# A change to a kernel

A Trainium2 kernel in raw Bass. Each change is traced through the code before it is run; then its result is given, and at the end why.

## The inputs

The reference program's inputs, by name, type and shape:

~~~text
x: float32 [8, 256, 256]
itok_B_6_14: int32 [8]
condB_dt: float32 [8]
L0_cond_ln_g: float32 [256]
L0_cond_ln_b: float32 [256]
L0_cond_subj_emb: float32 [32, 64]
L0_cond_hyp_w1: float32 [64, 128]
L0_cond_hyp_b1: float32 [128]
L0_cond_hyp_w2: float32 [128, 128]
L0_cond_hyp_b2: float32 [128]
L0_cond_sty_w1: float32 [128, 64]
L0_cond_sty_b1: float32 [64]
L0_cond_sty_w2: float32 [64, 512]
L0_cond_sty_b2: float32 [512]
L0_cond_router_w: float32 [256, 8]
L0_cond_exp_w1: float32 [8, 256, 1024]
L0_cond_exp_b1: float32 [8, 1024]
L0_cond_exp_w2: float32 [8, 1024, 256]
L0_cond_exp_b2: float32 [8, 256]
L1_cond_A_grid: float32 [2, 256, 256]
L1_cond_B_grid: float32 [3, 256, 256]
~~~

## The kernel

This version passes the check below. Parts that the changes do not touch are left out, as marked.

~~~python
from contextlib import ExitStack
import numpy as np
import concourse.bass as bass
from concourse import mybir
ALU = mybir.AluOpType
ACT = mybir.ActivationFunctionType
F32 = mybir.dt.float32
F32R = mybir.dt.float32r
BF16 = mybir.dt.bfloat16
F16 = mybir.dt.float16
I32 = mybir.dt.int32
AX_X = mybir.AxisListType.X
P = 128
NB, T, D = 8, 256, 256
N = NB * T
NJ = N // P
KD = D // P
E, FF, TOPK = 8, 1024, 2
S_SUB, SE, SH = 32, 64, 128
FB = FF // P
# ... lines 21 to 28 left out
C_IDENT = 0
C_PART = C_IDENT + P
C_BEFORE = C_PART + 2
C_LATER = C_BEFORE + P
C_SLOT = C_LATER + NJ * E
C_FRONT = C_SLOT + 2 * NS * E
# ... lines 35 to 41 stand in the diff
    return ROWS + s // 3 if s % 3 == 2 else 2 * (2 * (s // 3) + s % 3)
def cols_of_parity(s):
    return sum(width(n) for n in range(s % 2, s + 1, 2))
def stencil(n):
    d1, d2 = np.zeros((n, n)), np.zeros((n, n))
    for i in range(1, n - 1):
        d1[i, i - 1], d1[i, i + 1] = -0.5, 0.5
        d2[i, i - 1], d2[i, i], d2[i, i + 1] = 1, -2, 1
    d1[0, :3] = [-1.5, 2, -0.5]
    d1[-1, -3:] = [0.5, -2, 1.5]
    d2[0, :4] = [2, -5, 4, -1]
    d2[-1, -4:] = [-1, 4, -5, 2]
    return d1, d2
def constants():
    c = np.zeros((P, C_ALL), np.float32)
    p = np.arange(P)
    c[:, C_IDENT:C_IDENT + P] = np.eye(P)
    c[:, C_BEFORE:C_BEFORE + P] = p[:, None] < p[None, :]
    c[:, C_LATER:C_LATER + NJ * E] = np.tile(np.arange(E) > 0, NJ)
    lead = np.array([first_col(s) for s in range(NS)])
    c[:, C_SLOT:C_SLOT + NS * E] = np.repeat(lead // TB, E)
    c[:, C_SLOT + NS * E:C_SLOT + 2 * NS * E] = np.repeat(np.where(lead < ROWS, E, NC - 1 - lead), E)
# ... lines 64 to 69 stand in the diff
        c[:, C_EDGE + 8 * n:C_EDGE + 8 * n + 4] = w * m[0, :4]
        c[:, C_EDGE + 8 * n + 4:C_EDGE + 8 * n + 8] = w * m[-1, -4:]
        c[:, C_EDGE + 8 * n] += own
        c[:, C_EDGE + 8 * n + 7] += own
    return c
SMALL = {}
for _name, _rows, _cols in (("ln_g", P, KD), ("ln_b", P, KD), ("router_w", P, KD * E), ("hyp_b1", SH, 1),
                            ("hyp_b2", SH, 1), ("sty_b1", SH // 2, 1), ("sty_b2", P, 2 * D // P),
                            ("subj_emb", S_SUB, SE), ("hyp_w1", SE, SH), ("hyp_w2", SH, SH),
                            ("sty_w1", SH, SH // 2), ("sty_w2", SH // 2, 2 * D)):
# ... lines 80 to 82 left out
def pack(inputs):
# ... lines 84 to 86 left out
    for name, (rows, cols, at) in SMALL.items():
# ... lines 88 to 90 left out
        elif a.ndim == 1 and cols > 1:
            a = a.reshape(cols, P).T
        out[:rows, at:at + cols] = a.reshape(rows, cols)
    return out
def moe_then_stencil(nc, x, ids, dt, exp_w1, exp_b1, exp_w2, exp_b2, a_grid, b_grid, small, consts, out):
    h_rows = nc.dram_tensor("h_rows", (1 + N, D), F32, kind="Internal").ap()
    y_rows = nc.dram_tensor("y_rows", (TOPK * N, D), F32, kind="Internal").ap()
    ctx = ExitStack()
    with ctx:
        def sb(name, shape, dt_=F32):
            return ctx.enter_context(nc.sbuf_tensor(name, shape, dt_))
        def sem(name):
            return ctx.enter_context(nc.semaphore(name))
        psum = ctx.enter_context(nc.psum_tensor("psum", [P, 8, 512], F32))
        banks = [psum[:, i, :] for i in range(8)]
        x_sb = sb("x_sb", [P, NJ, D])
        cst = sb("cst", [P, C_ALL])
        ident = cst[:, C_IDENT:C_IDENT + P]
# ... lines 109 to 114 left out
        b2_all = sb("b2_all", [P, E, D])
        b1_all = sb("b1_all", [P, E, FB])
        grid = sb("grid", [P, 5, KD, D])
        gr = sb("gr", [P, 3, KD * D])
        dt_b = sb("dt_b", [P, NB])
# ... lines 120 to 122 left out
        with ExitStack() as phase:
            def own(name, shape, dt_=F32):
                return phase.enter_context(nc.sbuf_tensor(name, shape, dt_))
# ... lines 126 to 131 left out
            gathered = own("gathered", [P, 2, TB, D])
            y_sb = own("y_sb", [P, 2, TB, D])
# ... lines 134 to 138 left out
        with ExitStack() as phase:
            def own(name, shape, dt_=F32):
                return phase.enter_context(nc.sbuf_tensor(name, shape, dt_))
# ... lines 142 to 215 left out
        def part(name):
            rows, cols, at = SMALL[name]
            return small_sb[0:rows, at:at + cols]
        rw_sb = part("router_w").rearrange("p (k e) -> p k e", k=KD)
        emb, hw1, hw2, sw1, sw2 = (part(n) for n in ("subj_emb", "hyp_w1", "hyp_w2", "sty_w1", "sty_w2"))
        hb1, hb2, sbi1, sbi2 = (part(n) for n in ("hyp_b1", "hyp_b2", "sty_b1", "sty_b2"))
        ln_gain, ln_offset = part("ln_g"), part("ln_b")
        with ExitStack() as phase:
            def own(name, shape, dt_=F32):
# ... lines 225 to 235 stand in the diff
        sty_in = sem("sty_in")
        exp_in = sem("exp_in")
        grid_in = sem("grid_in")
        chain = sem("chain")
        half_set = sem("half_set")
# ... lines 241 to 276 left out
        src_ok, dst_ok = sem("src_ok"), sem("dst_ok")
        rows_in = [sem(f"rows_in{i}") for i in range(2)]
        y_out = [sem(f"y_out{i}") for i in range(2)]
        y_in = [[sem(f"y{c}_in{g}") for g in range(NB // 2)] for c in range(TOPK)]
# ... lines 281 to 292 stand in the diff
        out_tok = out.rearrange("b (q p) d -> p (b q) d", p=P)
        h_rows_tok = h_rows[1:1 + N, :].rearrange("(j p) d -> p j d", p=P)
        y_rows_tok = y_rows.rearrange("(c j p) d -> c p j d", c=TOPK, p=P)
        w1_of = exp_w1.rearrange("e (k p) f -> p e k f", p=P)
# ... lines 297 to 303 stand in the diff
        FIRST, ROUNDS = 4, 3
        assert NS == FIRST + TURNS * ROUNDS + 1
        def at_slot(k, m):
            return k if m is None else TURNS * m + (k - TURNS)
        def landed(k, m):
            return 16 * (k // 2 + 1) if m is None else 8 * TURNS * m + 16 * (k // 2 + 1) - 8 * TURNS
        def moved(k, m):
            per = 16 * cols_of_parity(TURNS - 1)
            return 16 * cols_of_parity(k) if m is None else per * m + 16 * cols_of_parity(k) - per
        def single(k, m):
            return k // 3 if m is None else TURNS // 3 * m + k // 3 - TURNS // 3
        def column(k, m):
            per = first_col(k + TURNS) - first_col(k)
            return first_col(k) if m is None else per * m + first_col(k) - per
        STYLE = 5
        CHUNK = 8
# ... lines 320 to 325 left out
        def _(sp):
            for i in range(4):
                sp.dma_start(x_sb[:, 4 * i:4 * i + 4, :], x_tok[:, 4 * i:4 * i + 4, :]).then_inc(x_in[i], 16)
                if i == 0:
                    sp.dma_start(small_sb[:, :], small[:, 0:SMALL_ALL]).then_inc(sty_in, 16)
            def load(dst, src, s):
                sp.dma_start(dst, src).then_inc(s, 16)
            load(cst[:, C_FRONT:C_ALL], consts[:, C_FRONT:C_ALL], grid_in)
            load(b1_all[:, :, :], small[:, SMALL_ALL:SMALL_ALL + B1_ALL].rearrange("p (e b) -> p e b", b=FB), exp_in)
            load(b2_all[:, :, :], exp_b2.rearrange("(a e) d -> a e d", a=1).partition_broadcast(P), exp_in)
            load(grid[:, 0:2, :, :], a_grid.rearrange("g (q p) d -> p g q d", p=P), grid_in)
            load(grid[:, 2:5, :, :], b_grid.rearrange("g (q p) d -> p g q d", p=P), grid_in)
            load(dt_b[:, :], dt.rearrange("(a b) -> a b", a=1).partition_broadcast(P), grid_in)
            for b in range(NB):
                sp.wait_ge(*rows_taken(b))
                for j in range(2 * b, 2 * b + 2):
                    sp.dma_start(h_rows_tok[:, j, :].rearrange("p (k n) -> p k n", k=KD),
                                 h_tok[:, j, :].rearrange("p (k n) -> p k n", k=KD)[:, :, 0:P]).then_inc(hrows_out, 16)
            def load_w1(k, m):
                s, par = at_slot(k, m), k % 2
                e = sp.value_load(e_idx[0:1, bass.DynSlice(s, 1)], min_val=0, max_val=E - 1)
                sp.wait_ge(w1_hi, s - 1)
                sp.wait_ge(w1_lo, s - 1)
                sp.dma_start(w1_raw[par].rearrange("p (k f) -> p k f", k=KD),
                             w1_of[:, bass.DynSlice(e, 1), :, :].rearrange("p e k f -> p (e k) f")
                             ).then_inc(w1_in[par], 16)
            def load_w2(k, m):
                s, par = at_slot(k, m), k % 2
                e = sp.value_load(e_idx[0:1, bass.DynSlice(s, 1)], min_val=0, max_val=E - 1)
                sp.wait_ge(w2_hi, s - 1)
                sp.wait_ge(w2_lo, s - 1)
                sp.dma_start(w2_raw[par].rearrange("p (b d) -> p b d", b=FB),
                             w2_of[:, bass.DynSlice(e, 1), :, :].rearrange("p e b d -> p (e b) d")
                             ).then_inc(w2_in[par], 16)
            sp.wait_ge(e_ok, 1)
            sp.wait_ge(back_t, NB)
            first_e = [sp.value_load(e_idx[0:1, s:s + 1], min_val=0, max_val=E - 1) for s in range(2)]
            for s in range(2):
                sp.dma_start(w1_raw[s].rearrange("p (k f) -> p k f", k=KD),
                             w1_of[:, bass.DynSlice(first_e[s], 1), :, :].rearrange("p e k f -> p (e k) f")
                             ).then_inc(w1_in[s], 16)
            sp.wait_ge(rows_in[0], moved(0, None))
            for s in range(2):
                sp.dma_start(w2_raw[s].rearrange("p (b d) -> p b d", b=FB),
# ... lines 370 to 375 left out
            with sp.Fori(1, ROUNDS + 1) as m:
# ... lines 377 to 383 left out
            sp.wait_ge(l2_done, NS)
            for par in range(2):
                sp.wait_ge(y_out[par], 16 * cols_of_parity(NS - 1 - par))
            for i in range(2):
                for c, buf in enumerate((Y1, Y2)):
                    sp.dma_start(buf[0][:, 2 * D * i:2 * D * i + 2 * D].rearrange("p (j d) -> p j d", j=2),
                                 y_rows_tok[c, :, 2 * i:2 * i + 2, :]).then_inc(y_first[c][i], 16)
            for g in range(1, NPAIR):
# ... lines 392 to 406 stand in the diff
            sp.wait_ge(hrows_out, 16 * (NJ + 1))
        @block.scalar
        def _(act):
            def load(dst, src, s):
                act.dma_start(dst, src).then_inc(s, 16)
            load(id_i[:, :], ids.rearrange("(a b) -> a b", a=1).partition_broadcast(S_SUB), sty_in)
            load(cst[:, 0:C_BEFORE], consts[:, 0:C_BEFORE], ident_in)
            load(cst[:, C_BEFORE:C_FRONT], consts[:, C_BEFORE:C_FRONT], cst_in)
            load(h_rows[0:1, :], x[0, 0:1, :], hrows_out)
            act.wait_ge(half_set, 1)
            act.activation(warm[:, :], half[:, :], ACT.Copy)
            def style(i):
                act.wait_ge(sty_pe, i + 1)
                if i == 0:
                    last = act.activation(se_t[:, :], banks[1][0:SE, 0:NB], ACT.Copy)
                elif i == 1:
                    last = act.activation(hy1[:, :], banks[1][:, 8:8 + NB], ACT.Relu, bias=hb1[:, 0:1])
                elif i == 2:
                    last = act.activation(hy2[:, :], banks[1][:, 16:16 + NB], ACT.Identity, bias=hb2[:, 0:1])
                elif i == 3:
                    last = act.activation(sy1[:, :], banks[1][0:SH // 2, 24:24 + NB], ACT.Relu, bias=sbi1[:, 0:1])
                else:
                    for c in range(4):
                        last = act.activation(sty[:, c, :], banks[1][:, 32 + 8 * c:40 + 8 * c], ACT.Identity,
                                              bias=sbi2[:, c:c + 1])
                last.then_inc(sty_act, 1)
            def front(b):
                act.wait_ge(fwd_t, b + 1)
                for k in range(KD):
                    last = act.activation(h_pre[:, k, T * b:T * b + T], banks[4 + b % 2][:, T * k:T * k + T],
                                          ACT.Identity, bias=ln_offset[:, k:k + 1], scale=ln_gain[:, k:k + 1])
                last.then_inc(pre_ok, 1)
            def styled(b):
                act.wait_ge(aff_ok, b + 1)
                for k in range(KD):
                    last = act.activation(hT[:, k, T * b:T * b + T], h_pre[:, k, T * b:T * b + T], ACT.Identity,
                                          bias=aff_b[:, b, k:k + 1], scale=aff_a[:, b, k:k + 1])
# ... lines 444 to 454 left out
            act.activation(gexp[:, :, :], gabs[:, :, :], ACT.Exp, scale=-1.0).then_inc(sty_act, 1)
# ... lines 456 to 469 left out
            def split_w1(k, m, first=False):
# ... lines 471 to 474 left out
                act.activation(w_split[:, 0, par, 0, :], w1_raw[par], ACT.Copy).then_inc(w1_hi, 1)
            def split_w2(k, m):
# ... lines 477 to 480 left out
                act.activation(w_split[:, 1, par, 0, :], w2_raw[par], ACT.Copy).then_inc(w2_hi, 1)
            def split_h(k, m):
# ... lines 483 to 486 left out
                act.activation(slot_h[:, par, 0, :, 0:n],
                               banks[7 if k == 1 else 6].rearrange("p (k n) -> p k n", k=KD)[:, :, 0:n],
                               ACT.Copy).then_inc(h_hi, 1)
            def relus(k, m, bank):
# ... lines 491 to 494 left out
                for i in range(2):
                    blk = 2 * bank + i
                    bias = b1_cur[:, par, blk:blk + 1]
                    if width(k) == 1:
                        last = act.activation(relu[:, bank, i, P:ST], banks[bank][:, ST * i + P:ST * i + ST],
                                              ACT.Identity, bias=bias)
                    else:
                        last = act.activation(relu[:, bank, i, :], banks[bank][:, ST * i:ST * i + ST],
                                              ACT.Relu, bias=bias)
                last.then_inc(part_ok if width(k) == 1 else relu_ok, 1)
            def high(k, m, bank):
# ... lines 506 to 509 left out
                act.activation(hid[:, par, 0, 2 * bank:2 * bank + 2, 0:n], relu[:, bank, :, 0:n],
                               ACT.Relu if width(k) == 1 else ACT.Copy).then_inc(hid_hi, 1)
            def step(k, m, last_slot=False):
                s, par = at_slot(k, m), k % 2
                e = act.value_load(e_idx[0:1, bass.DynSlice(s, 1)], min_val=0, max_val=E - 1)
                act.activation(b1_cur[:, par, :],
                               b1_all[:, bass.DynSlice(e, 1), :].rearrange("p e b -> p (e b)"),
                               ACT.Copy).then_inc(b1_ok, 1)
                if k == 0:
                    split_w2(k, m)
                elif not last_slot:
# ... lines 521 to 547 left out
            def relu_out(g):
                act.wait_ge(t_mm, g + 1)
                if g >= 2:
                    act.wait_ge(out_dma[g % 2], 16 * (g // 2))
                act.activation(OUT[g % 2].rearrange("p (i q d) -> p q i d", i=2, q=2),
                               psum[:, 2 * (g % 2):2 * (g % 2) + 2, :].rearrange("p q (i d) -> p q i d", i=2),
                               ACT.Relu).then_inc(t_relu, 1)
            act.wait_ge(grids_ok, 1)
# ... lines 556 to 565 stand in the diff
                                          bias=ones8[:, 0:1], scale=dt_n[:, 2 * g + i:2 * g + i + 1])
                last.then_inc(t_keep, 1)
            def gated(g):
                for c, y in enumerate((Y1, Y2)):
                    act.wait_ge(y_in[c][g], 16)
                    for j in range(4):
                        yj = y[g][:, D * j:D * j + D]
                        last = act.activation(yj, yj, ACT.Copy, scale=gates[:, c, 4 * g + j:4 * g + j + 1])
                    last.then_inc(t_gated, 1)
# ... lines 575 to 582 stand in the diff
                    elif g == 0:
                        act.wait_ge(t_f, 1)
                    elif g == 1:
# ... lines 586 to 594 stand in the diff
                    keep(g + 1)
                if g < NPAIR - 2:
# ... lines 597 to 609 stand in the diff
            pool.wait_ge(half_set, 1)
            def number(out, pattern, base=0, by_partition=0):
                pool.iota(out, pattern=pattern, base=base, channel_multiplier=by_partition,
                          allow_small_or_imprecise_dtypes=True).then_inc(iota_ok, 1)
            for i in range(NB + 3):
# ... lines 615 to 628 left out
            pool.tensor_tensor(e_cmp[:, :, :, :],
                               cst[0:1, C_SLOT:C_SLOT + 2 * NS * E].rearrange("p (c s e) -> p c s e", c=2, e=E),
                               t_off[0:1, :, :].rearrange("p c (a e) -> p c a e", a=1).broadcast_to([1, 2, NS, E]),
                               ALU.subtract).then_inc(e_link, 1)
# ... lines 633 to 636 left out
            pool.tensor_tensor(e_cmp[:, 0, :, :], e_cmp[:, 0, :, :], e_cmp[:, 1, :, :], ALU.mult).then_inc(e_link, 1)
# ... lines 638 to 673 left out
            def plus(g, c):
# ... lines 675 to 677 left out
                pool.tensor_tensor(field(g), field(g), (Y1, Y2)[c][g], ALU.add).then_inc(t_f_pool, 1)
            def add_y1(g):
                pool.wait_ge(t_gated, 2 * g - 1)
                pool.dma_start(field(g), Y1[g], accum_op=ALU.add).then_inc(y1_added[g], 16)
            def add_y2(g):
                pool.wait_ge(t_gated, 2 * g)
# ... lines 684 to 702 stand in the diff
            center(1)
            add_y2(2)
# ... lines 705 to 714 stand in the diff
                if i == 0:
                    pe.wait_ge(sty_in, 32)
                    pe.wait_ge(sty_dve, 1)
                    last = pe.matmul(banks[1][0:SE, 0:NB], emb[:, :], oh_s[:, :], start=True, stop=True)
                else:
                    pe.wait_ge(sty_act, i)
                if i == 1:
                    last = pe.matmul(banks[1][:, 8:8 + NB], hw1[:, :], se_t[:, :], start=True, stop=True)
                elif i == 2:
                    last = pe.matmul(banks[1][:, 16:16 + NB], hw2[:, :], hy1[:, :], start=True, stop=True)
                elif i == 3:
                    last = pe.matmul(banks[1][0:SH // 2, 24:24 + NB], sw1[:, :], hy2[:, :], start=True, stop=True)
                elif i == 4:
                    for c in range(4):
                        last = pe.matmul(banks[1][:, 32 + 8 * c:40 + 8 * c], sw2[:, P * c:P * c + P], sy1[:, :],
# ... lines 730 to 732 left out
            def forward(b):
# ... lines 734 to 736 left out
                for k in range(KD):
                    for q in range(2):
                        last = pe.transpose(banks[4 + b % 2][:, T * k + P * q:T * k + P * q + P],
                                            z[:, (2 * b + q) % 4, P * k:P * k + P], ident)
                last.then_inc(fwd_t, 1)
            def back(b):
# ... lines 743 to 745 left out
                for q in range(2):
                    for k in range(KD):
                        last = pe.matmul(banks[rows_bank(b) + q][:, P * k:P * k + P + E],
                                         hT[:, k, T * b + P * q:T * b + P * q + P], eye_rw[:, k, :],
                                         start=(k == 0), stop=(k == KD - 1), skip_group_check=True)
# ... lines 751 to 768 left out
            rank = banks[2][:, 0:(NJ + 1) * E]
# ... lines 770 to 775 left out
            for t in range(TOPK * NJ):
                if t % CHUNK == 0:
                    pe.wait_ge(ohrow_ok, t // CHUNK + 1)
                last = pe.matmul(banks[1][:, 128:128 + NC], oh_row[:, :, t], tok[:, :, t],
                                 start=(t == 0), stop=(t == TOPK * NJ - 1))
            last.then_inc(perm_mm, 1)
            def turn(k, m):
# ... lines 783 to 788 left out
                for d in range(KD):
                    for t in range(width(k)):
                        last = pe.transpose(banks[bank][:, ST * d + P * t:ST * d + P * t + P],
                                            gathered[:, par, t, P * d:P * d + P], ident)
                last.then_inc(tr_done, 1)
            PARTS = ((0, 0), (0, 1), (1, 0))
            def layer1(j, m):
# ... lines 796 to 800 left out
                for blk in range(FB):
# ... lines 802 to 807 left out
                    if width(j) == 1:
                        both = banks[bank][:, ST * (blk % 2):ST * (blk % 2) + ST].rearrange("p (h n) -> p h n", h=2)
                        for k in range(KD):
                            at = (k * FB + blk) * P
                            pe.matmul(both, w_split[:, 0, par, 0, at:at + P], slot_h[:, par, :, k, 0:P],
                                      start=(k == 0), stop=False)
                            last = pe.matmul(both[:, 0, :], w_split[:, 0, par, 1, at:at + P], slot_h[:, par, 0, k, 0:P],
                                             start=False, stop=(k == KD - 1))
                    for k in range(KD if width(j) == TB else 0):
                        for w, h in PARTS:
                            at = (k * FB + blk) * P
                            last = pe.matmul(banks[bank][:, ST * (blk % 2):ST * (blk % 2) + rows],
                                             w_split[:, 0, par, w, at:at + P], slot_h[:, par, h, k, 0:rows],
# ... lines 821 to 824 left out
            def layer2(k, m, halves=False):
# ... lines 826 to 831 left out
                for t in range(width(k)):
# ... lines 833 to 837 left out
                    for blk in range(FB):
                        for h, w in PARTS:
                            last = pe.matmul(banks[bank][:, D * t:D * t + D],
                                             hid[:, par, h, blk, P * t:P * t + P],
                                             w_split[:, 1, par, w, D * blk:D * blk + D],
# ... lines 843 to 852 left out
            layer1(0, None)
            for k in range(FIRST):
                step(k, None)
            with pe.Fori(1, ROUNDS + 1) as m:
# ... lines 857 to 896 stand in the diff
            def link(ins):
                steps[0] += 1
                ins.then_inc(chain, 1)
                dve.wait_ge(chain, steps[0])
            def chained(ins):
                steps[0] += 1
                ins.then_inc(chain, 1)
            link(dve.memset(ones8[:, :], 1.0))
            def front(i, tokens=True, channels=True):
# ... lines 906 to 915 left out
                if tokens and 0 <= b < NB:
# ... lines 917 to 919 left out
                    for j in range(2 * b, 2 * b + 2):
                        norm = dve.tensor_scalar(z[:, j % 4, :], x_sb[:, j, :], mv1[:, j, 0:1], rs1[:, j:j + 1],
                                                 ALU.subtract, ALU.mult)
                    norm.then_inc(z_ok, 1)
                if do_aff:
                    dve.wait_ge(rs2_ok, b1)
                    last = dve.tensor_tensor(aff_a[:, b0:b1, :], rs2[:, b0:b1, :],
                                             gam[:, :, b0:b1].rearrange("p k b -> p b k"), ALU.mult)
                if do_chan:
                    dve.wait_ge(pre_ok, chan + 1)
                    for k in range(KD):
                        last = dve.bn_stats(st2[:, chan, k, :], h_pre[:, k, T * chan:T * chan + T])
# ... lines 932 to 937 left out
                if do_aff:
                    last = dve.tensor_tensor(aff_m[:, b0:b1, :], mv2[:, b0:b1, :, 0], aff_a[:, b0:b1, :], ALU.mult)
# ... lines 940 to 943 left out
                if do_tok:
                    dve.tensor_scalar(var1[:, 2 * i:2 * i + 2], mv1[:, 2 * i:2 * i + 2, 1], 1e-5, None,
                                      ALU.add).then_inc(var1_ok, 1)
                if do_chan:
                    dve.tensor_scalar(var2[:, chan, :], mv2[:, chan, :, 1], 1e-8, None, ALU.add).then_inc(var2_ok, 1)
                if do_aff:
                    dve.tensor_tensor(aff_b[:, b0:b1, :], sty[:, KD:2 * KD, b0:b1].rearrange("p k b -> p b k"),
                                      aff_m[:, b0:b1, :], ALU.subtract).then_inc(aff_ok, b1 - b0)
            def rows(b):
                dve.wait_ge(back_t, b + 1)
                at = rows_bank(b)
                link(dve.tensor_copy(h_tok[:, 2 * b:2 * b + 2, 0:KD * P + E], psum[:, at:at + 2, 0:KD * P + E]))
# ... lines 956 to 1000 left out
            dve.tensor_tensor(m_bf[:, 0:NJ, :], oh[:, 0, :, :], oh[:, 1, :, :], ALU.add).then_inc(m_ok, 1)
            dve.tensor_tensor(gap[:, :], mx[:, 1, :], mx[:, 0, :], ALU.subtract).then_inc(gap_ok, 1)
# ... lines 1003 to 1046 left out
            dve.tensor_tensor(tok[:, :, :], oh_col[:, :, :], by_tile(token_of[:, :], NC),
                              ALU.mult).then_inc(tok_ok, 1)
            dve.wait_ge(chain, steps[0])
            dve.tensor_copy(e_idx[:, :], e_sum[:, :]).then_inc(e_ok, 1)
            for n in range(TC // CHUNK):
                at = slice(CHUNK * n, CHUNK * n + CHUNK)
# ... lines 1053 to 1062 left out
            row_read(src_cur[:, :, :].rearrange("p s t -> p (s t)"), slice(0, 2 * TB)).then_inc(src_ok, 2)
# ... lines 1064 to 1071 left out
            def source(k, m):
                s, par, w = at_slot(k, m), k % 2, width(k)
                dve.wait_ge(rows_in[par], moved(k - 2, m))
                at = column(k, m)
                dve.tensor_copy(src_cur[:, par, 0:w], src_i[:, bass.DynSlice(at, w)]).then_inc(src_ok, 1)
            def low_w1(k, m):
                s, par = at_slot(k, m), k % 2
                dve.wait_ge(w1_hi, s + 1)
                dve.tensor_tensor(w_split[:, 0, par, 1, :], w1_raw[par], w_split[:, 0, par, 0, :].bitcast(F32),
                                  ALU.subtract).then_inc(w1_lo, 1)
            def low_w2(k, m):
                s, par = at_slot(k, m), k % 2
                dve.wait_ge(w2_hi, s + 1)
                dve.tensor_tensor(w_split[:, 1, par, 1, :], w2_raw[par], w_split[:, 1, par, 0, :].bitcast(F32),
                                  ALU.subtract).then_inc(w2_lo, 1)
            def low_h(k, m):
                s, par, n = at_slot(k, m), k % 2, P * width(k)
                dve.wait_ge(h_hi, s + 1)
                dve.tensor_tensor(slot_h[:, par, 1, :, 0:n],
                                  banks[7 if k == 1 else 6].rearrange("p (k n) -> p k n", k=KD)[:, :, 0:n],
                                  slot_h[:, par, 0, :, 0:n].bitcast(F32), ALU.subtract).then_inc(h_lo, 1)
            def add_halves(k, m, bank):
                dve.wait_ge(part_ok, BANKS * single(k, m) + bank + 1)
                dve.tensor_tensor(relu[:, bank, :, 0:P], banks[bank].rearrange("p (i n) -> p i n", i=2)[:, :, 0:P],
                                  relu[:, bank, :, P:ST], ALU.add).then_inc(relu_ok, 1)
            def low_hid(k, m, bank):
                s, par, n = at_slot(k, m), k % 2, P * width(k)
                dve.wait_ge(hid_hi, BANKS * s + bank + 1)
                if width(k) == 1:
                    dve.scalar_tensor_tensor(out=hid[:, par, 1, 2 * bank:2 * bank + 2, 0:n], in0=relu[:, bank, :, 0:n],
                                             scalar=0.0, in1=hid[:, par, 0, 2 * bank:2 * bank + 2, 0:n].bitcast(F32),
                                             op0=ALU.max, op1=ALU.subtract).then_inc(hid_lo, 1)
                    return
                dve.tensor_tensor(hid[:, par, 1, 2 * bank:2 * bank + 2, 0:n], relu[:, bank, :, 0:n],
                                  hid[:, par, 0, 2 * bank:2 * bank + 2, 0:n].bitcast(F32),
                                  ALU.subtract).then_inc(hid_lo, 1)
            def finish(k, m, halves=False):
# ... lines 1109 to 1112 left out
                at = column(k, m)
                dve.tensor_copy(dst_cur[:, par, 0:w], dst_i[:, bass.DynSlice(at, w)]).then_inc(dst_ok, 1)
                y = banks[4 + par].rearrange("p (t d) -> p t d", t=TB)
                t0 = 0
                if halves:
                    dve.wait_ge(l2_half, 1)
                    dve.tensor_tensor(y_sb[:, par, 0:1, :], y[:, 0:1, :], b2_all[:, bass.DynSlice(e, 1), :],
                                      ALU.add).then_inc(y_half, 1)
                    y, t0 = banks[5 - par].rearrange("p (t d) -> p t d", t=TB), 1
                dve.wait_ge(l2_done, s + 1)
                dve.tensor_tensor(y_sb[:, par, t0:w, :], y[:, t0:w, :],
                                  b2_all[:, bass.DynSlice(e, 1), :].broadcast_to([P, w - t0, D]),
                                  ALU.add).then_inc(y_ok, 1)
# ... lines 1126 to 1165 left out
            dve.wait_ge(grid_in, 64)
            A0, A1, B0, B1, B2 = (grid[:, n, :, :].rearrange("p q d -> p (q d)") for n in range(5))
            dve.tensor_scalar(dt_n[:, :], dt_b[:, :], -1.0, None, ALU.mult)
            dve.tensor_tensor(gr[:, 0, :], B1, A1, ALU.subtract)
            dve.tensor_tensor(gr[:, 1, :], B1, A1, ALU.add)
            ew = cst[:, C_EDGE:C_EDGE + 24].rearrange("p (n c) -> p n c", n=3)
            for at, cols in ((slice(0, 4), slice(0, 4)), (slice(4, 8), slice(D - 4, D))):
                for n, gi, dst in ((0, 3, edge_w[:, 0, 0:KD, at]), (1, 1, edge_t[:, :, at]),
                                   (2, 4, edge_w[:, 1, 0:KD, at])):
                    last = dve.tensor_tensor(dst, grid[:, gi, :, cols], ew[:, n:n + 1, at].broadcast_to([P, KD, 4]),
                                             ALU.mult)
            link(last)
            link(dve.tensor_tensor(edge_w[:, 0, 0:KD, :], edge_w[:, 0, 0:KD, :], edge_t[:, :, :], ALU.add))
            dve.tensor_copy(edge_w[:, :, KD:2 * KD, :], edge_w[:, :, 0:KD, :])
            dve.tensor_scalar(gr[:, 2, :], B2, 0.5, None, ALU.mult)
            dve.tensor_scalar(gr[:, 0:2, :], gr[:, 0:2, :], 0.5, None, ALU.mult).then_inc(grids_ok, 1)
# ... lines 1182 to 1188 left out
            def edge_cols(v):
                ends = v.rearrange("p r (s c) -> p r s c", c=4)
                return ends[:, :, 0:D // 4:D // 4 - 1, :]
            def add_up():
                for i in range(2):
                    for c, y, dst in ((0, Y1, F0), (1, Y2, FV)):
                        dve.wait_ge(y_first[c][i], 16)
                        for j in range(2 * i, 2 * i + 2):
                            at = slice(D * j, D * j + D)
                            last = dve.scalar_tensor_tensor(
                                out=dst[0][:, at], in0=y[0][:, at], scalar=gates[:, c, j:j + 1],
                                in1=x_sb[:, j, :] if c == 0 else F0[0][:, at], op0=ALU.mult, op1=ALU.add)
# ... lines 1201 to 1203 left out
                        last.then_inc(t_first, 1)
                last.then_inc(t_f, 1)
            def wide(v):
                return v.rearrange("p (i n) -> p i n", i=2)
            def over(v):
# ... lines 1209 to 1263 stand in the diff
    import concourse.bacc as _bacc
    from concourse.bass_utils import run_bass_kernel_spmd as _run
    nc = _bacc.Bacc("TRN2", target_bir_lowering=False, num_devices=1)
    arrays, args = {}, []
    given = {name: np.ascontiguousarray(inputs[name]) for name in _INS}
# ... lines 1269 to 1271 left out
    args.append(nc.dram_tensor("out_0_dram", (NB, T, D), F32, kind="ExternalOutput").ap())
# ... lines 1273 to 1275 left out
~~~

## The check

Each version is built for the chip and then run in the instruction-level simulator with its race detector on. The run must end, and the outputs must be finite and agree with the reference within bounds. A version can fail by a data race, a semaphore race, a deadlock, NaN or inf, wrong values, a read of memory that it has not written, or a refusal by the build. The simulator fills memory that was never written with NaN and refuses most reads of bytes that still belong to an earlier tile. The race detector takes semaphore waits and drains, with what follows from them, as order. Queue order serves between TensorE's matmuls and transposes, except in the row-tile case below; on another engine it does not order a compute instruction's write after an earlier compute instruction's read, whatever the distance. It also counts as data races, when nothing orders them, two engines on one PSUM bank and 32-partition quadrant, reads included; two matmuls from different row tiles of one tiling mode into one bank and quadrant; and two Pool instructions in which different Q7 cores both read or both write the same 16 partitions, the cores being counted from each operand's start partition. A wait on an engine's compute instruction covers its earlier compute instructions. Most reads of SBUF or PSUM bytes last written under another tensor's name are refused, padding included.

## Change 1, to the kernel above

~~~diff
--- before.py
+++ after.py
@@ -35,7 +35,8 @@
 C_D1 = C_FRONT
 C_D2 = C_D1 + KD * T
 C_EDGE = C_D2 + KD * T
-C_ALL = C_EDGE + 24
+C_NEXT = C_EDGE + 24
+C_ALL = C_NEXT + KD * P
 def width(s):
     return 1 if s % 3 == 2 else TB
 def first_col(s):
@@ -64,6 +65,10 @@
     c[:, C_PART] = p
     c[:, C_PART + 1] = p + 1
     d1, d2 = stencil(T)
+    for q in range(KD):
+        row, other = (P - 1, P) if q == 0 else (P, P - 1)
+        for n, m in enumerate((0.5 * d2, d1)):
+            c[2 * q + n, C_NEXT + P * q + row % P] = m[row, other]
     c[:, C_D1:C_D1 + KD * T] = d1.T.reshape(KD, P, T).transpose(1, 0, 2).reshape(P, -1)
     c[:, C_D2:C_D2 + KD * T] = 0.5 * d2.T.reshape(KD, P, T).transpose(1, 0, 2).reshape(P, -1)
     for n, (m, w, own) in enumerate(((d2, 0.5, 1.0), (d1, -1.0, 0.0), (d1, 1.0, 0.0))):
@@ -225,11 +230,13 @@
                 return phase.enter_context(nc.sbuf_tensor(name, shape, dt_))
             Y1, Y2 = ([own(f"{n}_{g}", [P, 4 * D])[:, :] for g in range(NB // 2)] for n in ("t_y1", "t_y2"))
             F0, FV = ([own(f"{n}_0", [P, 4 * D])[:, :]] for n in ("t_f0", "t_f"))
-            GG, GF, PA, PB, CC, U1, U2, PP, PQ, SM, OUT = (
+            GG, GF, PA, PB, CC, U1, U2, PP, OUT = (
                 [own(f"{n}_{par}", [P, 4 * D])[:, :] for par in range(2)]
-                for n in ("t_keep", "t_kept", "t_a0f", "t_b2f", "t_d1b2f",
-                          "t_u1", "t_b0f", "t_pf", "t_qf", "t_cols", "t_out"))
+                for n in ("t_keep", "t_kept", "t_a0f", "t_b2f", "t_d1b2f", "t_u1", "t_b0f", "t_pf", "t_out"))
+            PQ = own("t_qf", [P, 4 * D])[:, :]
+            NEXT = [own(f"t_next_{par}", [P, 2 * D]) for par in range(2)]
             FD = [psum[:, 4 + 2 * par:6 + 2 * par, :].rearrange("p b n -> p (b n)") for par in range(2)]
+            SUM = [psum[:, 2 * par:2 * par + 2, :].rearrange("p q (i d) -> p i q d", i=2) for par in range(2)]
             edge_p = own("edge_p", [P, 2, 2, 4, 2, 4])
         x_in = [sem(f"x_in{i}") for i in range(4)]
         ident_in, cst_in = sem("ident_in"), sem("cst_in")
@@ -281,12 +288,15 @@
         y_first = [[sem(f"y{c}_first{i}") for i in range(2)] for c in range(TOPK)]
         t_first = sem("t_first")
         t_f, t_u2 = sem("t_f"), sem("t_u2")
-        t_u1, t_s, t_gf, t_mm, t_relu = (sem(n) for n in ("t_u1", "t_s", "t_gf", "t_mm", "t_relu"))
+        t_u1, t_s, t_mm, t_relu = (sem(n) for n in ("t_u1", "t_s", "t_mm", "t_relu"))
+        t_open, t_seed = sem("t_open"), sem("t_seed")
+        next_clear, ends_clear = sem("next_clear"), sem("ends_clear")
+        next_in = [sem(f"next_in{par}") for par in range(2)]
         y1_added = {g: sem(f"y1_added{g}") for g in range(2, NB // 2)}
         y2_added = {g: sem(f"y2_added{g}") for g in range(2, NB // 2)}
         t_keep, t_fd, t_gated = sem("t_keep"), sem("t_fd"), sem("t_gated")
         t_f_pool = sem("t_f_pool")
-        t_gf_pool, t_s_pool = sem("t_gf_pool"), sem("t_s_pool")
+        t_gf_pool = sem("t_gf_pool")
         out_dma = [sem(f"out_dma{i}") for i in range(3)]
         grids_ok = sem("grids_ok")
         x_tok = x.rearrange("b (q p) d -> p (b q) d", p=P)
@@ -297,7 +307,7 @@
         w2_of = exp_w2.rearrange("e (b p) d -> p e b d", b=FB)
         block = ctx.enter_context(nc.Block())
         NPAIR = NB // 2
-        MERGED = (1, NPAIR - 1)
+        LAST = NPAIR - 1
         def field(g):
             return FV[0] if g == 0 else x_sb[:, 4 * g:4 * g + 4, :].rearrange("p j d -> p (j d)")
         TURNS = 6
@@ -392,15 +402,30 @@
                 for c, buf in enumerate((Y1, Y2)):
                     sp.dma_start(buf[g].rearrange("p (j d) -> p j d", j=4),
                                  y_rows_tok[c, :, 4 * g:4 * g + 4, :]).then_inc(y_in[c][g], 16)
-            for g in range(NPAIR - 1):
+            def rows_next(g):
+                par = g % 2
+                if g >= 2:
+                    sp.wait_ge(t_mm, g - 1)
+                else:
+                    sp.wait_ge(next_clear, par + 1)
+                for n, (u, ready) in enumerate(((U2, t_u2), (U1, t_u1))):
+                    sp.wait_ge(ready, g + 1)
+                    for q, row in ((0, 0), (1, P - 1)):
+                        sp.dma_start(NEXT[par][2 * q + n:2 * q + n + 1, :].rearrange("p (i d) -> p i d", i=2),
+                                     u[par][row:row + 1, :].rearrange("p (i q d) -> p i q d", i=2, q=KD)[:, :, 1 - q, :]
+                                     ).then_inc(next_in[par], 16)
+            rows_next(0)
+            for g in range(LAST):
+                if g + 1 < LAST:
+                    rows_next(g + 1)
                 sp.wait_ge(t_relu, g + 1)
                 sp.dma_start(out_tok[:, 4 * g:4 * g + 4, :],
                              OUT[g % 2].rearrange("p (j d) -> p j d", j=4)).then_inc(out_dma[g % 2], 16)
-            g = NPAIR - 1
-            for q in range(2):
-                sp.wait_ge(t_relu, NPAIR + q)
-                sp.dma_start(out_tok[:, 4 * g + q:4 * g + 4:2, :],
-                             OUT[g % 2].rearrange("p (i q d) -> p q i d", i=2, q=2)[:, q]).then_inc(out_dma[2], 16)
+            for i in range(2):
+                sp.wait_ge(t_relu, NPAIR + i)
+                sp.dma_start(out_tok[:, 4 * LAST + 2 * i:4 * LAST + 2 * i + 2, :],
+                             OUT[LAST % 2][:, 512 * i:512 * i + 512].rearrange("p (q d) -> p q d", q=2)
+                             ).then_inc(out_dma[2], 16)
             sp.wait_ge(out_dma[0], 16 * (NPAIR // 2))
             sp.wait_ge(out_dma[1], 16 * (NPAIR // 2 - 1))
             sp.wait_ge(out_dma[2], 32)
@@ -556,10 +581,8 @@
             act.wait_ge(l2_done, NS)
             act.wait_ge(y_ok, NS)
             def keep(g):
-                if g == 2:
-                    act.wait_ge(t_gf, 1)
-                elif g > 2:
-                    act.wait_ge(t_gf_pool, g - 2)
+                if g >= 2:
+                    act.wait_ge(t_gf_pool, g - 1)
                 for i in range(2):
                     last = act.activation(GG[g % 2][:, 512 * i:512 * i + 512],
                                           grid[:, 3, :, :].rearrange("p q d -> p (q d)"), ACT.Identity,
@@ -575,8 +598,7 @@
             keep(0)
             for g in range(NPAIR):
                 if g >= 2:
-                    act.wait_ge(t_s, g - 1)
-                    act.wait_ge(t_u2, g - 1)
+                    act.wait_ge(t_u1, g - 1)
                 for i in range(2):
                     if g == 0 and i == 0:
                         act.wait_ge(t_first, 1)
@@ -586,9 +608,8 @@
                         act.wait_ge(t_f_pool, 2)
                     else:
                         act.wait_ge(y2_added[g], 16)
-                    last = act.activation(FD[g % 2][:, 512 * i:512 * i + 512], field(g)[:, 512 * i:512 * i + 512],
-                                          ACT.Copy, scale=dt_b[:, 2 * g + i:2 * g + i + 1])
-                last.then_inc(t_fd, 1)
+                    act.activation(FD[g % 2][:, 512 * i:512 * i + 512], field(g)[:, 512 * i:512 * i + 512],
+                                          ACT.Copy, scale=dt_b[:, 2 * g + i:2 * g + i + 1]).then_inc(t_fd, 1)
                 if g == 0:
                     gated(1)
                 if g < NPAIR - 1:
@@ -597,13 +618,12 @@
                     gated(g + 2)
                 if g >= 1:
                     relu_out(g - 1)
-            for q in range(2):
-                act.wait_ge(t_mm, NPAIR + q)
-                if q == 0:
-                    act.wait_ge(out_dma[(NPAIR - 1) % 2], 16 * ((NPAIR - 1) // 2))
-                act.activation(OUT[(NPAIR - 1) % 2].rearrange("p (i q d) -> p q i d", i=2, q=2)[:, q],
-                               banks[2 * ((NPAIR - 1) % 2) + q].rearrange("p (i d) -> p i d", i=2),
-                               ACT.Relu).then_inc(t_relu, 1)
+            for i in range(2):
+                act.wait_ge(t_mm, NPAIR + i)
+                if i == 0:
+                    act.wait_ge(out_dma[LAST % 2], 16 * (LAST // 2))
+                act.activation(OUT[LAST % 2][:, 512 * i:512 * i + 512].rearrange("p (q d) -> p q d", q=2),
+                               SUM[LAST % 2][:, i], ACT.Relu).then_inc(t_relu, 1)
         @block.gpsimd
         def _(pool):
             pool.memset(half[:, :], -0.5).then_inc(half_set, 1)
@@ -684,19 +704,22 @@
                 pool.wait_ge(y1_added[g], 16)
                 pool.dma_start(field(g), Y2[g], accum_op=ALU.add).then_inc(y2_added[g], 16)
             def center(g):
-                if g == 1:
+                if g == 0:
+                    pool.wait_ge(t_f, 1)
+                elif g == 1:
                     pool.wait_ge(t_f_pool, 2)
                 else:
                     pool.wait_ge(y2_added[g], 16)
                 pool.wait_ge(t_keep, g + 1)
-                pool.wait_ge(t_u1, g)
-                if g == 2:
-                    pool.wait_ge(t_mm, 1)
+                if g >= 1:
+                    pool.wait_ge(t_u1, g)
+                if g >= 2:
+                    pool.wait_ge(t_mm, g - 1)
                 pool.tensor_tensor(GF[g % 2], GG[g % 2], field(g), ALU.mult).then_inc(t_gf_pool, 1)
-            def merge(g):
-                pool.wait_ge(t_s, g + 1)
-                pool.wait_ge(t_gf_pool, g)
-                pool.tensor_tensor(SM[g % 2], SM[g % 2], GF[g % 2], ALU.add).then_inc(t_s_pool, 1)
+            for par in range(2):
+                pool.memset(NEXT[par][:, :], 0.0).then_inc(next_clear, 1)
+            pool.memset(PQ.rearrange("p (r d) -> p r d", d=D)[:, :, 0:D:D - 1], 0.0).then_inc(ends_clear, 1)
+            center(0)
             plus(1, 0)
             plus(1, 1)
             add_y1(2)
@@ -705,10 +728,7 @@
             add_y1(3)
             center(2)
             add_y2(3)
-            merge(1)
-            pool.wait_ge(t_s_pool, 1)
             center(3)
-            merge(2)
         @block.tensor
         def _(pe):
             def style(i):
@@ -857,40 +877,55 @@
                 for k in range(FIRST, FIRST + TURNS):
                     step(k, m)
             layer2(NS - 1, None, halves=True)
-            def rows_mm(g, q, w, v, k, start=False, stop=False):
+            pe.wait_ge(grid_in, 64)
+            pe.wait_ge(y_first[0][0], 16)
+            for par in range(2):
+                for q in range(2):
+                    last = pe.matmul(banks[2 * par + q], ident, cst[:, C_D1:C_D1 + KD * T], start=True, stop=False,
+                                     skip_group_check=True)
+                last.then_inc(t_open, 1)
+            def rows_mm(g, q, w, v, k, i=None):
                 v = v.rearrange("p (i q d) -> p q i d", i=2, q=2)
-                return pe.matmul(banks[2 * (g % 2) + q].rearrange("p (i d) -> p i d", i=2), w, v[:, k, :, :],
-                                 start=start, stop=stop)
-            def along_rows(g, col, u, start=False):
+                out = banks[2 * (g % 2) + q].rearrange("p (i d) -> p i d", i=2)
+                if i is not None:
+                    return pe.matmul(out[:, i, :], w, v[:, k, i, :], start=False, stop=False, skip_group_check=True)
+                return pe.matmul(out, w, v[:, k, :, :], start=False, stop=False, skip_group_check=True)
+            def own_rows(g, col, u):
+                for q in range(2):
+                    at = col + T * q + P * q
+                    rows_mm(g, q, cst[:, at:at + P], u[g % 2], q)
+            def all_rows(g, col, u, i=None):
                 for q in range(2):
                     for k in range(2):
                         at = col + T * k + P * q
-                        rows_mm(g, q, cst[:, at:at + P], u[g % 2], k, start=start and k == 0)
-            def columns(g):
-                if MERGED[0] <= g < MERGED[1]:
-                    pe.wait_ge(t_s_pool, g)
-                else:
+                        last = rows_mm(g, q, cst[:, at:at + P], u[g % 2], k, i)
+                return last
+            def next_rows(g):
+                pe.wait_ge(next_in[g % 2], 64 * (g // 2 + 1))
+                for q in range(2):
+                    last = pe.matmul(banks[2 * (g % 2) + q], cst[:, C_NEXT + P * q:C_NEXT + P * q + P],
+                                     NEXT[g % 2][:, :], start=False, stop=False, skip_group_check=True)
+                last.then_inc(t_mm, 1)
+            def added(g, v):
+                for q in range(2):
+                    rows_mm(g, q, ident, v[g % 2], q)
+            for g in range(NPAIR):
+                pe.wait_ge(t_seed, g + 1)
+                if g < LAST:
                     pe.wait_ge(t_s, g + 1)
-                for q in range(2):
-                    last = rows_mm(g, q, ident, SM[g % 2], q, stop=True)
-                    if g == NPAIR - 1 or q == 1:
-                        last.then_inc(t_mm, 1)
-            for g in range(NPAIR):
-                if g >= 2:
-                    pe.wait_ge(t_relu, g - 1)
-                if g in (0, NPAIR - 1):
-                    pe.wait_ge(*((t_gf, 1) if g == 0 else (t_gf_pool, g)))
-                    for q in range(2):
-                        rows_mm(g, q, ident, GF[g % 2], q, start=True)
+                    added(g, PP)
                 pe.wait_ge(t_u2, g + 1)
-                along_rows(g, C_D2, U2, start=(MERGED[0] <= g < MERGED[1]))
-                if g >= 2:
-                    columns(g - 1)
-                pe.wait_ge(t_u1, g + 1)
-                along_rows(g, C_D1, U1)
-                if g == 0:
-                    columns(g)
-            columns(NPAIR - 1)
+                (own_rows if g < LAST else all_rows)(g, C_D2, U2)
+                if g >= 1:
+                    next_rows(g - 1)
+                pe.wait_ge(t_gf_pool, g + 1)
+                added(g, GF)
+                if g < LAST:
+                    pe.wait_ge(t_u1, g + 1)
+                    own_rows(g, C_D1, U1)
+            for i in range(2):
+                pe.wait_ge(t_u1, NPAIR + i)
+                all_rows(LAST, C_D1, U1, i).then_inc(t_mm, 1)
         @block.vector
         def _(dve):
             steps = [0]
@@ -1209,55 +1244,59 @@
                 return v.rearrange("p (a n) -> p a n", a=1).broadcast_to([P, 2, 512])
             def rows_of(v):
                 return v.rearrange("p (r d) -> p r d", d=D)
-            def center_first():
-                dve.wait_ge(t_f, 1)
-                dve.wait_ge(t_keep, 1)
-                dve.tensor_tensor(GF[0], GG[0], field(0), ALU.mult).then_inc(t_gf, 1)
+            def across(n):
+                return gr[:, n, :].rearrange("p (a q d) -> p a q d", a=1, q=2).broadcast_to([P, 2, 2, D])
+            def images(v):
+                return v.rearrange("p (i q d) -> p i q d", i=2, q=2)
             def products(g):
                 par = g % 2
                 f, a, b = FD[par], PA[par], PB[par]
+                fv, total = images(f), SUM[par]
+                ends = psum[:, 2 * par:2 * par + 2, :].rearrange("p q (i d) -> p (q i) d", i=2)[:, :, 0:D:D - 1]
                 if g >= 2:
                     dve.wait_ge(t_mm, g - 1)
-                dve.wait_ge(t_fd, g + 1)
-                dve.tensor_tensor(wide(U2[par]), over(B0), wide(f), ALU.mult).then_inc(t_u2, 1)
-                dve.tensor_tensor(wide(b), over(gr[:, 2, :]), wide(f), ALU.mult)
+                    dve.wait_ge(t_relu, g - 1)
+                else:
+                    dve.wait_ge(t_open, par + 1)
+                if g == LAST:
+                    dve.wait_ge(t_fd, 2 * g + 2)
+                    dve.wait_ge(ends_clear, 1)
+                    dve.tensor_tensor(images(PQ)[:, :, :, 1:D - 1], across(1)[:, :, :, 0:D - 2], fv[:, :, :, 0:D - 2],
+                                      ALU.mult)
+                else:
+                    dve.memset(ends, 0.0)
+                    for i in range(2):
+                        at = slice(i, i + 1) if g == 0 else slice(0, 2)
+                        dve.wait_ge(t_fd, i + 1 if g == 0 else 2 * g + 2)
+                        last = dve.tensor_tensor(total[:, at, :, 1:D - 1], across(1)[:, at, :, 0:D - 2],
+                                                 fv[:, at, :, 0:D - 2], ALU.mult)
+                        if g > 0:
+                            break
+                    last.then_inc(t_seed, 1)
                 for kind in range(2):
                     last = dve.tensor_tensor(edge_p[:, par, kind, :, :, :], edge_cols(rows_of(f)),
                                              edge_w[:, kind, :, :].rearrange("p r (s c) -> p r s c", s=2), ALU.mult)
-                link(last)
+                chained(last)
+                dve.tensor_tensor(images(PP[par])[:, :, :, 1:D - 1], across(0)[:, :, :, 2:D], fv[:, :, :, 2:D], ALU.mult)
+                dve.wait_ge(chain, steps[0])
+                last = dve.tensor_reduce(rows_of(PP[par])[:, :, 0:D:D - 1], edge_p[:, par, 0, :, :, :], AX_X, ALU.add)
+                if g < LAST:
+                    last.then_inc(t_s, 1)
+                else:
+                    link(last)
+                    dve.tensor_tensor(total, images(PP[par]), images(PQ), ALU.add).then_inc(t_seed, 1)
+                dve.tensor_tensor(wide(U2[par]), over(B0), wide(f), ALU.mult).then_inc(t_u2, 1)
                 bv, cv = rows_of(b), rows_of(CC[par])
                 dve.tensor_reduce(cv[:, :, 0:D:D - 1], edge_p[:, par, 1, :, :, :], AX_X, ALU.add)
-                dve.tensor_reduce(rows_of(SM[par])[:, :, 0:D:D - 1], edge_p[:, par, 0, :, :, :], AX_X, ALU.add)
-                def first_of_rows():
-                    return dve.tensor_tensor(cv[:, :, 1:D - 1], bv[:, :, 2:D], bv[:, :, 0:D - 2], ALU.subtract)
-                def own_columns():
-                    return dve.tensor_tensor(wide(a), over(A0), wide(f), ALU.mult)
-                def rows_out():
-                    dve.tensor_tensor(U1[par], CC[par], a, ALU.subtract).then_inc(t_u1, 1)
-                def both_columns():
-                    dve.tensor_tensor(wide(PP[par]), over(gr[:, 0, :]), wide(f), ALU.mult)
-                    return dve.tensor_tensor(wide(PQ[par]), over(gr[:, 1, :]), wide(f), ALU.mult)
-                if g == 0:
-                    own_columns()
-                    both_columns()
-                    link(first_of_rows())
-                    rows_out()
-                else:
-                    first_of_rows()
-                    link(own_columns())
-                    rows_out()
-                    link(both_columns())
-            def along_columns(g):
-                par = g % 2
-                pv, qv = rows_of(PP[par]), rows_of(PQ[par])
-                dve.tensor_tensor(rows_of(SM[par])[:, :, 1:D - 1], pv[:, :, 2:D], qv[:, :, 0:D - 2],
-                                  ALU.add).then_inc(t_s, 1)
+                chained(dve.tensor_tensor(wide(b), over(gr[:, 2, :]), wide(f), ALU.mult))
+                dve.tensor_tensor(wide(a), over(A0), wide(f), ALU.mult)
+                dve.wait_ge(chain, steps[0])
+                link(dve.tensor_tensor(cv[:, :, 1:D - 1], bv[:, :, 2:D], bv[:, :, 0:D - 2], ALU.subtract))
+                for at in (slice(0, 1024),) if g < LAST else (slice(0, 512), slice(512, 1024)):
+                    dve.tensor_tensor(U1[par][:, at], CC[par][:, at], a[:, at], ALU.subtract).then_inc(t_u1, 1)
             add_up()
             for g in range(NPAIR):
-                if g == 0:
-                    center_first()
                 products(g)
-                along_columns(g)
 _INS = ['x', 'itok_B_6_14', 'condB_dt', 'L0_cond_exp_w1', 'L0_cond_exp_b1', 'L0_cond_exp_w2', 'L0_cond_exp_b2',
         'L1_cond_A_grid', 'L1_cond_B_grid']
 def kernel(**inputs):
~~~

### Trace

1. Hunks in order.
   - Constants: C_NEXT adds 256 columns of `cst`, holding the coefficients that cross the row-block seam.
   - Tail buffers: SM goes, PQ becomes single, NEXT (two of [P, 512]) is new. SUM names banks 0-1 (par 0) and 2-3 (par 1) by image; FD stays banks 4-7.
   - Semaphores: t_open, t_seed, next_clear, ends_clear and next_in are added; t_gf and t_s_pool go.
   - SP: `rows_next`, and the last output split by image instead of by q.
   - ACT: t_fd counts per image, `keep` waits on t_gf_pool, and the last relus go by image.
   - Pool: memsets of NEXT and of the PQ ends, plus center(0); merge goes.
   - PE: opening matmuls, `own_rows`, `next_rows`, and a last pair split by image.
   - DVE: seeds go into PSUM and `products` is reordered.

2. Are the seam coefficients right? For q=0, row 127 needs row 128, so c[0] and c[1] hold 0.5*d2[127,128] and d1[127,128] at column 127. `rows_next` puts block 1-q=1, row 0 of U2 and then U1 into NEXT partitions 0 and 1. For q=1, partitions 2 and 3 take row 127 of block 0, and the coefficients sit at column 0 of the second 128. The other lhsT rows are zero. The one-sided stencils stay inside their own block, so nothing else crosses the seam. `load(cst[:, C_FRONT:C_ALL]...)` fetches the new columns.

3. Does NEXT hold defined data? The matmul reads all 128 partitions. `pool.memset(NEXT[par][:, :], 0.0)` covers them, and SP waits `next_clear, par + 1` before its first row DMAs. Four DMAs give 64, matching `64 * (g // 2 + 1)`. For g=2, SP waits t_mm 1, which is next_rows(0), the reader of NEXT[0]. The Pool lines before the memsets are left out, so the order against the earlier phase's bytes is not shown. The SBUF total cannot be formed either; cst grows by 1 KiB.

4. Do the seeds get added to rather than overwritten? The Trainium skill's PSUM page says VectorE writes leave the has_written bits alone, and that a matmul without first_mm accumulates where the bit is set. The opening matmuls write 512 columns on 128 partitions of banks 0-3 with start=True, so every bit is set. Every later tail matmul has start=False. DVE waits t_open par+1, so its seed lands after the opening matmul. The opening operands need cst: grid_in has four loads, giving 64, and PE waits 64.

5. First trip, g=0. ACT writes FD image 0 to bank 4 and increments t_fd to 1; DVE reads only that image. ACT writes image 1 to bank 5, with t_fd 2. Each image of FD is one whole bank, so the ACT write and the DVE read use different banks. DVE zeroes columns 0 and 255 and writes columns 1 to 254, then increments t_seed. PE waits t_seed 1 and t_s 1 before `added(g, PP)`. Operands are legal: each tensor_tensor has one PSUM input at most, and the outputs are fp32.

6. Are DVE's own dependencies covered? Both edge_p products precede the chained increment, and DVE waits on it before the PP reduce. `chained` on b is waited for before cv reads b, and `link` on cv covers a. For LAST, `link(last)` covers PP and the PQ interior; the PQ ends come from Pool under ends_clear.

7. Middle trip, g=2. DVE waits t_mm 1 and t_relu 1 before writing banks 0-1, so PE and ACT have finished pair 0 there. ACT's FD[0] rewrite waits t_u1 1, which follows all pair-0 FD reads. U1[0] and U2[0] are rewritten after t_mm 1, which needed next_in 64, so SP's row DMAs have finished reading.

8. Could the waits deadlock? SP rows_next(1) needs t_u1 2, and DVE products(1) needs only t_open 2 and t_fd 4. PE g=1 then reaches next_rows(0), t_mm becomes 1, and relu_out(0) gives t_relu 1. SP stores pair 0 before rows_next(2), which needs DVE g=2, and that needs t_relu 1. On Pool, center(2) needs t_mm 1 and t_u1 2, and center(3) needs t_mm 2 and t_u1 3. No cycle shows.

9. Last trip, g=3, par 1, banks 2 and 3. U1 comes in two halves, so t_u1 goes 3, 4, 5. PE runs `pe.wait_ge(t_u1, NPAIR + i)` and `all_rows(LAST, C_D1, U1, i).then_inc(t_mm, 1)`. With i=0 it waits for 4, writes columns 0-255 of both bank 2 and bank 3, and t_mm becomes 4 after three next_rows. With i=1 it waits for 5 and writes columns 256-511 of the same two banks.

10. What does ACT read meanwhile? `act.wait_ge(t_mm, NPAIR + i)` with i=0 passes at 4, and out_dma[1] >= 16 is the other wait. It then reads `SUM[LAST % 2][:, i]`. SUM is `"p q (i d) -> p i q d"`, so [:, 0] is columns 0-255 of bank 2 and columns 0-255 of bank 3. Is PE's i=1 group held until that read ends? Its only wait is t_u1 5, raised by DVE's second subtract, which waits on nothing from ACT's last relu. ACT's i=0 read does not wait for t_mm 5. Nothing orders the two.

11. Do disjoint columns excuse it? The PSUM page says accesses of two engines to the same bank and quadrant collide even at disjoint columns. Both cover all 128 partitions. The removed code split by q, so ACT read bank 2 while PE worked on bank 3; the split by image put both halves in both banks.

12. Weighing. The values, counts and waits elsewhere trace through. The fault found is the pair in steps 9 and 10: ACT's relu of image 0 and PE's image-1 matmuls on banks 2 and 3, unordered on every schedule. The hidden space total and the Pool memsets remain lesser doubts. The forecast is a data race reported as a PSUM bank conflict at the tail of the last pair.

Verdict before the run: it fails with a data race (chance of passing: 5 in 100).

### Result

The version failed with a data race.

~~~text
PsumBankConflict: PSUM bank conflict (core 0): Activation READ(psum) and the earlier PE WRITE(psum) both use PSUM bank 2, partitions 0-31, and nothing orders them: the earlier instruction is PE instruction #2175 and engine Activation is only synchronized with PE instructions through #2173.
Prior Instruction I-3070 :  PE Matmult out=[dt.float32@psum_set+1280:[[4096, 128], [1, 256]]] in=[dt.float32@t_u1_1_set+768:[[1024, 128], [1, 256]], dt.float32@cst_set+1010:[[2058, 128], [1, 128]]] start_tensor_calc=False stop_tensor_calc=False tile_size=(128, 128) tile_position=(0, 0) 
Current Instruction I-1321 : ACT Activation wait:S[out_dma1]>=16 out=[dt.float32@t_out_1_set:[[1024, 128], [1, 512]]] in=[dt.float32@psum_set+1024:[[4096, 128], [512, 2], [1, 256]], 0, 1, 0] func=ActivationFunctionType.Relu  update:S[t_relu]++1
~~~

## Trying a fix

Steps 9 to 11 found it. The PE write at psum_set+1280, columns 256-511 of bank 2, is image 1's #2175; `t_mm` 4 covers PE only through #2173. A repair needs image 1's matmuls to wait for `t_relu` 4, keeping image 0's early relu.

~~~diff
--- before.py
+++ after.py
@@ -926,4 +926,6 @@
             for i in range(2):
                 pe.wait_ge(t_u1, NPAIR + i)
+                if i == 1:
+                    pe.wait_ge(t_relu, NPAIR)
                 all_rows(LAST, C_D1, U1, i).then_inc(t_mm, 1)
         @block.vector
~~~

`t_relu` reaches 4 only at the last pair's image-0 relu, so PE writes banks 2 and 3 after that read. That relu needs `t_mm` 4 and `out_dma[1]` 16, neither of which needs image 1, so no cycle forms. The image-1 relu already waits for `t_mm` 5, and the fifth `t_relu` increment follows the new wait. Wrong values or a check made later in the run remain the smaller risks. Chance of passing: 90 in 100.

The patched version passed the check.

The passing run confirms that the added wait on `t_relu` removes the conflict, and the values hold; the patched version was not run on a chip. The patch cures the fault and keeps the split by image. It gives up the overlap of the image-1 matmuls with image 0's relu. "A repair needs" is too strong: ACT's first relu could instead wait for `t_mm` at `NPAIR + 1`, which gives up the same overlap.

## Why change 1 failed

The deciding rule is in the check's text, and the Trainium skill's PSUM page agrees: two engines on one bank and quadrant collide even at disjoint columns. By that page an actual overlap on a chip raises `PSUM_COLLISION` and mostly corrupts the read; not run there. Before the change, each last relu read one bank by q, and the count it waited for came after that bank's last matmul.

The trace in hindsight. The verdict before the run was right, and steps 9 to 11 decided it.

Step 3 rested on left-out lines: the Pool work before the NEXT memsets, and the space total. The failing version was built and ran as far as this conflict, which settles the space. The patched version keeps those memsets, the seeds written into PSUM and the seam rows, so under the simulator those doubts close as well.

To carry over. When a PSUM tail is re-split so that one engine drains a part while TensorE fills the next, map each part to bank and quadrant: parts that are disjoint columns of the same bank and quadrant still need a wait that orders the read and the next part's matmuls, in either direction.
